# A change to a kernel

A Trainium2 kernel in Tile for eight cores. Each change is traced through the code before it is run; then its result is given, and at the end why.

## The inputs

From the reference program:

~~~python
kernel_name = 'mk_xattn_ffn_d1_seqx_r4_258176'
~~~

The reference program's inputs, by name, type and shape, before any split over the cores:

~~~text
x: bfloat16 [32, 100, 256]
ctx_1024: bfloat16 [32, 361, 256]
L0_xattn_Wq: bfloat16 [256, 256]
L0_xattn_bq: bfloat16 [256]
L0_xattn_Wk: bfloat16 [256, 256]
L0_xattn_bk: bfloat16 [256]
L0_xattn_Wv: bfloat16 [256, 256]
L0_xattn_bv: bfloat16 [256]
L0_xattn_gamma: bfloat16 [256]
L0_xattn_beta: bfloat16 [256]
L0_ffn_ln_g: bfloat16 [256]
L0_ffn_ln_b: bfloat16 [256]
L0_ffn_rW: bfloat16 [256, 8]
L0_ffn_rb: bfloat16 [8]
L0_ffn_W1: bfloat16 [8, 256, 512]
L0_ffn_b1: bfloat16 [8, 512]
L0_ffn_W2: bfloat16 [8, 512, 256]
L0_ffn_b2: bfloat16 [8, 256]
~~~

## The kernel

This version passes the check below.

~~~python
import itertools
from concourse import mybir
import concourse.bass as bass
from concourse.libnrt import (
    PhysicalAddress,
    get_dma_mask_from_physical,
    logical_to_physical_core_id,
)
F = mybir.ActivationFunctionType
A = mybir.AluOpType
X = mybir.AxisListType.X
BF = mybir.dt.bfloat16
F32 = mybir.dt.float32
I32 = mybir.dt.int32
EPS = 1e-5
NB, SQ, SK, D, H, DH, E, HF = 4, 100, 361, 256, 16, 16, 8, 512
T = NB * SQ
KW = 368
CORES = ("core_a", "core_b", "hbm")
def input_shard_spec():
    return {"x": (CORES, None, None), "ctx_1024": (CORES, None, None)}
def rows(t):
    return t[:].flatten_outer_dims()
def to_rank0(arm):
    rank = arm.logical % 8
    dst = logical_to_physical_core_id(arm.logical - rank, arm.node_id_4 & 1, trn_type="TRN2")
    pa = PhysicalAddress.from_phys(dst)
    assert pa.rid == arm.pa.rid
    masks = []
    for r in range(1, 8):
        src = logical_to_physical_core_id(arm.logical - rank + r, arm.node_id_4 & 1, trn_type="TRN2")
        masks.append(get_dma_mask_from_physical(src, dst))
    incs = sum(bin(m).count("1") for m in masks)
    return rank, pa, masks[rank - 1] if rank else 0, incs
def kernel(tc, ins, outs):
    nc = tc.nc
    with (
        tc.sbuf_pool(name="const", bufs=1) as cp,
        tc.sbuf_pool(name="work", bufs=2) as wk,
        tc.psum_pool(name="ps_st", bufs=2) as ps_st,
        tc.psum_pool(name="ps_mm", bufs=3) as ps_mm,
        tc.psum_pool(name="ps_av", bufs=1) as ps_av,
        tc.manual_schedule(engines={mybir.EngineType.Pool}),
    ):
        fast_path(tc, nc, ins, outs, cp, wk, ps_st, ps_mm, ps_av)
def fast_path(tc, nc, ins, outs, cp, wk, ps_st, ps_mm, ps_av):
    x = cp.tile([128, NB, D], BF, name="x")
    xin = rows(ins["x"])
    cT = [cp.tile([128, 2, KW], BF, name=f"cT{b}") for b in range(NB)]
    starts = [0, SK, 2 * SK, NB * SK - KW]
    ctx = rows(ins["ctx_1024"])
    wn = {n: cp.tile([128, 2, D], BF, name="wn" + n) for n in "qkv"}
    def load_x(b):
        n = 4 if b < NB - 1 else 3
        nc.sync.dma_start(out=x[0:32 * n, b, :], in_=bass.AP(tensor=xin.tensor, offset=b * SQ * D, ap=[[25 * D, n], [D, 32], [1, D]]))
        if n == 3:
            nc.sync.dma_start(out=x[96:121, b, :], in_=xin[NB * SQ - 25:NB * SQ, :])
            nc.sync.dma_start(out=x[121:128, b, :], in_=xin[0:7, :])
    def load_c(b):
        nc.sync.dma_start_transpose(out=cT[b][:], in_=ctx[starts[b]:starts[b] + KW, :])
    def load_w(n, eng):
        eng.dma_start(out=wn[n][:], in_=ins["L0_xattn_W" + n][:].rearrange("(c p) i -> p c i", p=128))
    vq = cp.tile([2, 128], BF, name="vq")
    load_x(0)
    load_w("q", nc.scalar)
    load_w("k", nc.scalar)
    load_c(0)
    dum = cp.tile([1, 2], F32, name="dum")
    ones = cp.tile([128, 128], BF, name="ones")
    nc.gpsimd.memset(ones[:], 1.0)
    ident = cp.tile([128, 128], BF, name="ident")
    nc.gpsimd.affine_select(out=ident[:], in_=ones[:], pattern=[[-1, 128]], compare_op=A.is_equal, fill=0.0, base=0, channel_multiplier=1)
    sel = cp.tile([128, 4, 25], BF, name="sel")
    nc.gpsimd.tensor_copy(sel[:], ident[:].rearrange("p (g r) -> p g r", r=32)[:, :, 0:25])
    mh = cp.tile([128, 2 * NB], F32, name="mh")
    nc.gpsimd.memset(mh[:], -0.5)
    mi = cp.tile([128, 4], I32, name="mi")
    nc.gpsimd.iota(mi[:], pattern=[[-16, 4]], base=64, channel_multiplier=1)
    nc.gpsimd.dma_start(out=vq[:], in_=ins["L0_xattn_bq"][:].rearrange("(c p) -> c p", p=128))
    nc.scalar.activation(dum[:], mh[0:1, 0:2], F.Exp)
    mv1 = cp.tile([128, NB, 2], F32, name="mv1")
    rs1 = cp.tile([128, NB], F32, name="rs1")
    dec = cp.tile([128, NB, D], BF, name="dec")
    def ln1(b):
        st = wk.tile([128, 6], F32, name="bst")
        nc.vector.bn_stats(st[:], x[:, b, :])
        nc.vector.bn_aggr(mv1[:, b, :], st[:])
        ve1 = wk.tile([128, 1], F32, name="ve1")
        nc.vector.tensor_scalar(ve1[:], mv1[:, b, 1:2], EPS, None, A.add)
        nc.gpsimd.tensor_tensor(rs1[:, b:b + 1], ve1[:], mh[:, 0:1], A.pow)
        nc.vector.tensor_scalar(dec[:, b, :], x[:, b, :], mv1[:, b, 0:1], rs1[:, b:b + 1], A.subtract, A.mult)
    mand = tc.manual_schedule(engines={mybir.EngineType.DVE})
    mand.__enter__()
    man = tc.manual_schedule(engines={mybir.EngineType.PE, mybir.EngineType.Activation})
    man.__enter__()
    mi2 = cp.tile([128, 4], I32, name="mi2")
    nc.vector.tensor_scalar(mi2[:], mi[:], 63, None, A.bitwise_and)
    mask4 = cp.tile([128, 4], F32, name="mask4")
    nc.vector.tensor_scalar(mask4[:], mi2[:], 16.0, None, A.is_lt)
    mask = cp.tile([128, 4, SQ], BF, name="mask")
    for m in range(4):
        nc.vector.tensor_scalar(mask[:, m, :], ones[:, 0:SQ], mask4[:, m:m + 1], None, A.mult)
    ln1(0)
    load_w("v", nc.sync)
    for b in range(1, NB):
        load_x(b)
        load_c(b)
    bv = cp.tile([128, D], BF, name="bv")
    gam = cp.tile([128, D], BF, name="gam")
    bet = cp.tile([128, D], BF, name="bet")
    rb = cp.tile([SQ, E], BF, name="rb")
    for t, n in ((bv, "L0_xattn_bv"), (bet, "L0_xattn_beta"), (gam, "L0_xattn_gamma"), (rb, "L0_ffn_rb")):
        nc.sync.dma_start(out=t[:], in_=ins[n][:].partition_broadcast(t.shape[0]))
    vr = cp.tile([36, 128], BF, name="vr")
    nc.sync.dma_start(out=vr[32:34, :], in_=ins["L0_ffn_ln_g"][:].rearrange("(c p) -> c p", p=128))
    nc.sync.dma_start(out=vr[34:36, :], in_=ins["L0_ffn_ln_b"][:].rearrange("(c p) -> c p", p=128))
    nc.sync.dma_start(out=vr[0:32, :], in_=ins["L0_ffn_b1"][:].rearrange("e (c p) -> (e c) p", p=128))
    rW = cp.tile([128, 2, E], BF, name="rW")
    nc.sync.dma_start(out=rW[:], in_=ins["L0_ffn_rW"][:].rearrange("(c p) e -> p c e", p=128))
    b2 = cp.tile([E, D], BF, name="b2")
    nc.sync.dma_start(out=b2[:], in_=ins["L0_ffn_b2"][:, :])
    w1 = [cp.tile([128, 4, 2, HF], BF, name=f"w1{h}") for h in range(2)]
    w2 = [cp.tile([128, 4, 4, D], BF, name=f"w2{h}") for h in range(2)]
    for h in range(2):
        es = slice(4 * h, 4 * h + 4)
        nc.sync.dma_start(out=w1[h][:], in_=ins["L0_ffn_W1"][es].rearrange("e (c p) f -> p e c f", p=128))
        nc.sync.dma_start(out=w2[h][:], in_=ins["L0_ffn_W2"][es].rearrange("e (c p) f -> p e c f", p=128))
    wT = {}
    def wtrans(n, eng):
        wT[n] = cp.tile([128, 2, D], BF, name="wT" + n)
        p = ps_mm.tile([128, 2, D], BF, name="mm")
        for i in range(2):
            for o in range(2):
                nc.tensor.transpose(p[:, i, 128 * o:128 * o + 128], wn[n][:, o, 128 * i:128 * i + 128], ident[:])
        eng(wT[n][:], p[:])
    wtrans("q", nc.vector.tensor_copy)
    qv = ps_mm.tile([128, 2], BF, name="mm")
    nc.tensor.transpose(qv[:], vq[:], ident[0:2, 0:2])
    bqT = cp.tile([128, 2], F32, name="bqT")
    nc.scalar.copy(bqT[:], qv[:])
    wtrans("k", nc.scalar.copy)
    vT = cp.tile([128, 36], F32, name="vT")
    b1c = lambda e, c: vT[:, 4 * e + c:4 * e + c + 1]
    bqc = lambda c: bqT[:, c:c + 1]
    lgc = lambda c: vT[:, 32 + c:33 + c]
    lbc = lambda c: vT[:, 34 + c:35 + c]
    def vecs():
        vps = ps_mm.tile([128, 36], BF, name="mm")
        nc.tensor.transpose(vps[:], vr[:], ident[0:36, 0:36])
        nc.vector.tensor_copy(vT[:], vps[:])
    kT = [cp.tile([128, 2, KW], BF, name=f"kT{b}") for b in range(NB)]
    unit = cp.tile([1, 4, 32], BF, name="unit")
    nc.gpsimd.memset(unit[:], 0.0)
    nc.gpsimd.memset(unit[:, :, DH:DH + 1], 1.0)
    va = [cp.tile([128, 3, H, 32], BF, name=f"va{b}") for b in range(NB)]
    for b in range(NB):
        nc.gpsimd.memset(va[b][:, :, :, DH:32], 0.0)
        nc.gpsimd.memset(va[b][:, :, :, DH:DH + 1], 1.0)
    NP = 8
    pts = [cp.tile([128, 3 * 800], BF, name=f"pt{i}") for i in range(NP)]
    io8 = cp.tile([SQ, E], F32, name="io8")
    io8i = cp.tile([SQ, E], I32, name="io8i")
    nc.gpsimd.iota(io8i[:], pattern=[[1, E]], base=0, channel_multiplier=0)
    nc.gpsimd.tensor_copy(io8[:], io8i[:])
    ee = cp.tile([SQ, NB], F32, name="ee")
    nc.gpsimd.memset(ee[:], 2.718281828459045)
    zz = cp.tile([E, 400], BF, name="zz")
    nc.gpsimd.memset(zz[:], 0.0)
    qm = [cp.tile([128, 2, 4, SQ], BF, name=f"qm{b}") for b in range(NB)]
    def qproj(b):
        dps = ps_mm.tile([128, 2, 128], BF, name="mm")
        for c in range(2):
            nc.tensor.transpose(dps[:, c, :], dec[:, b, 128 * c:128 * c + 128], ident[:])
        dT = wk.tile([128, 2, SQ], BF, name="dT")
        nc.vector.tensor_copy(dT[:].rearrange("p c (g r) -> p c g r", r=25), dps[:].rearrange("p c (g r) -> p c g r", r=32)[:, :, :, 0:25])
        yield
        qps = ps_mm.tile([128, 2, SQ], F32, name="mm")
        for o in range(2):
            for c in range(2):
                nc.tensor.matmul(qps[:, o, :], wT["q"][:, c, 128 * o:128 * o + 128], dT[:, c, :], start=c == 0, stop=c == 1)
        qs = wk.tile([128, 2, SQ], BF, name="qs")
        nc.vector.tensor_tensor(qs[:], qps[:], bqT[:].unsqueeze(2).to_broadcast([128, 2, SQ]), A.add)
        nc.vector.tensor_tensor(qm[b][:], qs[:].unsqueeze(2).to_broadcast([128, 2, 4, SQ]), mask[:].unsqueeze(1).to_broadcast([128, 2, 4, SQ]), A.mult)
        yield
    def qmask(b, r, o):
        return qm[b][r, o, :, :]
    rs3s = [cp.tile([128, 2], F32, name=f"rs3{b}") for b in range(NB)]
    def base(b):
        sc = wk.tile([128, 2], F32, name="sc")
        nc.gpsimd.tensor_scalar(sc[:, 0:1], rs3s[b][:, 0:1], 1.0, None, A.add)
        nc.gpsimd.tensor_tensor(sc[:, 1:2], rs3s[b][:, 0:1], mv3[:, b, 0:1], A.mult)
        nc.gpsimd.tensor_scalar(s0[:, b, :], x1[:, b, :], sc[:, 0:1], sc[:, 1:2], A.mult, A.subtract)
    xb = cp.tile([128, NB, D], F32, name="xb")
    x1 = cp.tile([128, NB, D], F32, name="x1")
    mv2 = cp.tile([128, NB, 2], F32, name="mv2")
    mv3 = cp.tile([128, NB, 2], F32, name="mv3")
    rcd = cp.tile([128, NB, H], F32, name="rcd")
    s0 = cp.tile([128, NB, D], BF, name="s0")
    lg = cp.tile([SQ, NB, E], F32, name="lg")
    zT = [cp.tile([128, 2, 2 * SQ], BF, name=f"zT{g}") for g in range(2)]
    def kproj(b):
        for o in range(2):
            kps = ps_mm.tile([128, KW], F32, name="mm")
            for c in range(2):
                nc.tensor.matmul(kps[:], wT["k"][:, c, 128 * o:128 * o + 128], cT[b][:, c, :], start=c == 0, stop=c == 1)
            nc.scalar.copy(kT[b][:, o, :], kps[:])
            yield
    def vproj(b):
        for c3 in range(3):
            vps = ps_mm.tile([128, D], F32, name="mm")
            for c in range(2):
                nc.tensor.matmul(vps[:], cT[b][:, c, 120 * c3:120 * c3 + 128], wT["v"][:, c, :], start=c == 0, stop=c == 1)
            nc.vector.tensor_tensor(va[b][:, c3, :, 0:DH], vps[:].rearrange("p (h d) -> p h d", h=H), bv[:].rearrange("p (h d) -> p h d", h=H), A.add)
            if c3 == 0 and b == NB - 1:
                nc.gpsimd.memset(va[b][0:KW - SK, 0, :, :], 0.0)
            yield
    def krows(b, c3):
        return 120 if c3 < 2 else (121 if b < NB - 1 else 128)
    def score(i):
        b, o, c3 = i // 6, i // 3 % 2, i % 3
        pt = pts[2 * b + o]
        st = ps_st.tile([128, 2, 512], F32, name="st")
        for j in range(2):
            r = slice(64 * j, 64 * j + 64)
            nc.tensor.matmul(st[:, j, 0:400], kT[b][r, o, 120 * c3:120 * c3 + 128], qmask(b, r, o), start=True, stop=True)
        nc.scalar.activation(pt[:, 800 * c3:800 * c3 + 800].rearrange("p (j n) -> p j n", j=2), st[:, :, 0:400], F.Exp)
    avs, tps = {}, {}
    def values(b, o):
        if o == 0:
            avs[b] = ps_av.tile([128, 512], F32, name="av")
            nc.tensor.matmul(avs[b][:, 4 * SQ:512], unit[:].rearrange("p g c -> p (g c)"), ones[0:1, 0:512 - 4 * SQ], start=True, stop=True)
        avp, pt = avs[b], pts[2 * b + o]
        for m in range(4):
            for c3 in range(3):
                k = krows(b, c3)
                for j in range(2):
                    g = 2 * o + j
                    c = 800 * c3 + 400 * j + 100 * m
                    nc.tensor.matmul(avp[32 * g:32 * g + 32, SQ * m:SQ * m + SQ], va[b][0:k, c3, 4 * g + m, :], pt[0:k, c:c + SQ], start=c3 == 0, stop=c3 == 2)
            if m % 2:
                yield
        if o:
            tp = tps[b] = wk.tile([128, H, 32], F32, name="tp")
            nc.vector.transpose(out=tp[:], in_=avp[:].rearrange("p (r j) -> p j r", j=H))
            nc.vector.reciprocal(rcd[:, b, :], tp[:, :, DH])
    def post(b):
        g, gb = divmod(b, 2)
        tp = tps[b]
        yield
        z = wk.tile([128, D], F32, name="z")
        nc.vector.tensor_tensor(z[:].rearrange("q (h d) -> q h d", h=H), tp[:, :, 0:DH], rcd[:, b, :].unsqueeze(2).to_broadcast([128, H, DH]), A.mult)
        r = wk.tile([128, D], F32, name="r")
        nc.vector.tensor_tensor(r[:], z[:], dec[:, b, :], A.add)
        st = wk.tile([128, 6], F32, name="bst")
        nc.vector.bn_stats(st[:], r[:])
        nc.vector.bn_aggr(mv2[:, b, :], st[:])
        ve = wk.tile([128, 1], F32, name="ve")
        nc.vector.tensor_scalar(ve[:], mv2[:, b, 1:2], EPS, None, A.add)
        rs = wk.tile([128, 1], F32, name="rs")
        nc.gpsimd.tensor_tensor(rs[:], ve[:], mh[:, 0:1], A.pow)
        yield
        n = wk.tile([128, D], F32, name="n")
        nc.vector.scalar_tensor_tensor(n[:], r[:], mv2[:, b, 0:1], gam[:], A.subtract, A.mult)
        nc.vector.scalar_tensor_tensor(x1[:, b, :], n[:], rs[:], xb[:, b, :], A.mult, A.add)
        yield
        st = wk.tile([128, 6], F32, name="bst")
        nc.vector.bn_stats(st[:], x1[:, b, :])
        nc.vector.bn_aggr(mv3[:, b, :], st[:])
        ve = wk.tile([128, 2], F32, name="ve3")
        nc.vector.tensor_scalar(ve[:, 0:1], mv3[:, b, 1:2], EPS, None, A.add)
        nc.vector.tensor_scalar(ve[:, 1:2], mv3[:, b, 1:2], 1.0 + EPS, EPS * EPS, A.mult, A.add)
        rs3 = rs3s[b]
        nc.gpsimd.tensor_tensor(rs3[:], ve[:], mh[:, 0:2], A.pow)
        yield
        zn = wk.tile([128, D], BF, name="zn")
        nc.vector.tensor_scalar(zn[:], x1[:, b, :], mv3[:, b, 0:1], rs3[:, 1:2], A.subtract, A.mult)
        yield
        zps = ps_mm.tile([128, 2, 128], BF, name="mm")
        for c in range(2):
            nc.tensor.transpose(zps[:, c, :], zn[:, 128 * c:128 * c + 128], ident[:])
        for c in range(2):
            nc.vector.tensor_scalar(zT[g][:, c, gb * SQ:(gb + 1) * SQ].rearrange("p (g r) -> p g r", r=25), zps[:, c, :].rearrange("p (g r) -> p g r", r=32)[:, :, 0:25], lgc(c), lbc(c), A.mult, A.add)
        yield
        lps = ps_mm.tile([SQ, E], F32, name="mm")
        for c in range(2):
            nc.tensor.matmul(lps[:], zT[g][:, c, gb * SQ:(gb + 1) * SQ], rW[:, c, :], start=c == 0, stop=c == 1)
        nc.vector.tensor_tensor(lg[:, b, :], lps[:], rb[:], A.add)
    wb = [cp.tile([128, 2, E, SQ], BF, name=f"wb{g}") for g in range(2)]
    wrT = [cp.tile([E, 2 * SQ], BF, name=f"wrT{g}") for g in range(2)]
    def route(g):
        bs = slice(2 * g, 2 * g + 2)
        m8 = wk.tile([SQ, 2, 8], F32, name="m8")
        ix = wk.tile([SQ, 2, 8], mybir.dt.uint32, name="ix")
        for i in range(2):
            nc.vector.max(m8[:, i, :], lg[:, 2 * g + i, :])
            nc.vector.max_index(ix[:, i, :], m8[:, i, :], lg[:, 2 * g + i, :])
        dl = wk.tile([SQ, 2], F32, name="dl")
        nc.vector.tensor_tensor(dl[:], m8[:, :, 1], m8[:, :, 0], A.subtract)
        e2 = wk.tile([SQ, 2], F32, name="e2")
        nc.gpsimd.tensor_tensor(e2[:], ee[:, 0:2], dl[:], A.pow)
        yield
        ixf = wk.tile([SQ, 2, 2], F32, name="ixf")
        nc.vector.tensor_copy(ixf[:], ix[:, :, 0:2])
        oh = wk.tile([SQ, 2, 2, E], F32, name="oh")
        for k in range(2):
            nc.vector.tensor_tensor(oh[:, k], io8[:].unsqueeze(1).to_broadcast([SQ, 2, E]), ixf[:, :, k:k + 1].to_broadcast([SQ, 2, E]), A.is_equal)
        dn = wk.tile([SQ, 2], F32, name="dn")
        nc.vector.tensor_scalar(dn[:], e2[:], 1.0, 1e-8, A.add, A.max)
        wt = wk.tile([SQ, 2, 2], F32, name="wt")
        nc.vector.reciprocal(wt[:, :, 0], dn[:])
        nc.vector.tensor_tensor(wt[:, :, 1], wt[:, :, 0], e2[:], A.mult)
        for k in range(2):
            nc.vector.tensor_tensor(oh[:, k], oh[:, k], wt[:, :, k:k + 1].to_broadcast([SQ, 2, E]), A.mult)
        wrt = wk.tile([SQ, 2, E], BF, name="wrt")
        nc.vector.tensor_tensor(wrt[:], oh[:, 0], oh[:, 1], A.add)
        yield
        wps = ps_mm.tile([E, 2, SQ], BF, name="mm")
        for i in range(2):
            nc.tensor.transpose(wps[:, i, :], wrt[:, i, :], ident[0:SQ, 0:SQ])
        nc.vector.tensor_copy(wrT[g][:], wps[:].rearrange("e b t -> e (b t)"))
        for i in range(2):
            yield
            for eh in range(2):
                wps = ps_mm.tile([128, 4, SQ], F32, name="mm")
                for e in range(4):
                    ex = 4 * eh + e
                    nc.tensor.matmul(wps[:, e, :], wrt[:, i, ex:ex + 1].to_broadcast([SQ, 128]), ident[0:SQ, 0:SQ], start=True, stop=True)
                (nc.scalar.copy if g == 0 else nc.vector.tensor_copy)(wb[g][:, i, 4 * eh:4 * eh + 4, :], wps[:])
    mine = [cp.tile([SQ, 2, D], BF, name=f"mine{g}") for g in range(2)]
    N = 2 * SQ
    accs, hids = {}, {}
    def up(k):
        g, e = divmod(k, E)
        hp = ps_st.tile([128, 2, 512], F32, name="st")
        hid = wk.tile([128, 4, N], BF, name="hid")
        for f in range(4):
            for c in range(2):
                nc.tensor.matmul(hp[:, f // 2, N * (f % 2):N * (f % 2) + N], w1[e // 4][:, e % 4, c, 128 * f:128 * f + 128], zT[g][:, c, :], start=c == 0, stop=c == 1)
        for f in range(4):
            nc.scalar.activation(hid[:, f, :], hp[:, f // 2, N * (f % 2):N * (f % 2) + N], F.Gelu, bias=b1c(e, f))
        hids[k] = hid
    def down(k):
        g, e = divmod(k, E)
        if e == 0:
            accs[g] = ps_mm.tile([128, 2, N], F32, name="mm")
            nc.tensor.matmul(accs[g][:], zz[:, 0:128], zz[:], start=True, stop=False, skip_group_check=True)
            for o in range(2):
                nc.tensor.matmul(accs[g][:, o, :], b2[:, 128 * o:128 * o + 128], wrT[g][:], start=False, stop=False, skip_group_check=True)
        hw = wk.tile([128, 4, N], BF, name="hw")
        nc.vector.tensor_tensor(hw[:].rearrange("p f (b t) -> p f b t", b=2), hids[k][:].rearrange("p f (b t) -> p f b t", b=2), wb[g][:, :, e, :].unsqueeze(1).to_broadcast([128, 4, 2, SQ]), A.mult)
        for f in range(4):
            for o in range(2):
                nc.tensor.matmul(accs[g][:, o, :], w2[e // 4][:, e % 4, f, 128 * o:128 * o + 128], hw[:, f, :], start=False, stop=e == E - 1 and f == 3, skip_group_check=True)
    def finish(g):
        oT = wk.tile([128, 2, N], BF, name="oT")
        nc.vector.tensor_copy(oT[:], accs[g][:])
        yield
        fps = ps_mm.tile([SQ, 2, D], F32, name="mm")
        for i in range(2):
            nc.tensor.matmul(fps[:, i, :], sel[:].rearrange("p g r -> p (g r)"), s0[:, 2 * g + i, :], start=True, stop=False)
            for o in range(2):
                nc.tensor.matmul(fps[:, i, 128 * o:128 * o + 128], oT[:, o, i * SQ:(i + 1) * SQ], ident[:], start=False, stop=o == 1)
        nc.vector.tensor_copy(mine[g][:], fps[:])
    every = [cp.tile([SQ, 8, 2 * D], BF, name=f"every{g}") for g in range(2)]
    out_v = outs[0][:].rearrange("(r g b) q d -> g q r b d", r=8, g=2)
    def exchange():
        with tc.collective(replica_groups=[list(range(8))], shared_outs=[e[:] for e in every], sems=2) as cc:
            for arm in tc.SwitchCoreId([mybir.EngineType.Pool, mybir.EngineType.SP], n=512):
                rank, pa, mask_, incs = to_rank0(arm)
                for g in range(2):
                    if rank:
                        cc.remote_dma(every[g][:, rank, :], mine[g][:].rearrange("q b d -> q (b d)"), remote_sem=cc.sems[g], pid=pa.pnc, routing_id=pa.rid, dma_engine_mask=mask_)
                    else:
                        nc.sync.dma_start(out=out_v[g][:, 0], in_=mine[g][:])
                if rank == 0:
                    cc.wait_entry_barrier(synchronizes=[])
                    for g in range(2):
                        cc.wait_inc(cc.sems[g], incs, acquire=[every[g][:, 1:8, :]])
                        for b in range(2):
                            nc.sync.dma_start(out=out_v[g][:, 1:8, b], in_=every[g][:, 1:8, b * D:(b + 1) * D])
    def run(*gens):
        for gen in gens:
            for _ in gen:
                pass
    def vtrans():
        wtrans("v", nc.vector.tensor_copy)
        yield
    run(qproj(0))
    run(kproj(0))
    score(0)
    man.__exit__(None, None, None)
    def feed(b):
        ln1(b)
        yield
        yield from qproj(b)
        yield from kproj(b)
    side = [(0, feed(1)), (0, vtrans()), (0, vproj(0)), (4, feed(2)), (4, values(0, 0)), (7, values(0, 1)), (7, vproj(1)), (8, feed(3)), (10, values(1, 0)),
            (13, values(1, 1)), (13, vproj(2)), (16, values(2, 0)), (16, vproj(3)), (19, values(2, 1))]
    units = (lo for lo, gen in side for _ in itertools.chain([0], gen))
    chains = (0 for gen in (post(0), post(1)) for _ in gen)
    need = next(units, 99)
    for i in range(24):
        if i:
            score(i)
        n = 0
        while n < 3 and need <= i:
            need = next(units, 99)
            n += 1
        if i == 8:
            mand.__exit__(None, None, None)
            vecs()
        if i == 7:
            for b in range(NB):
                nc.gpsimd.tensor_tensor(xb[:, b, :], x[:, b, :], bet[:], A.add)
        if i >= 9:
            with tc.high_priority():
                next(chains, None)
    run(units)
    with tc.high_priority():
        run(chains)
    with tc.high_priority():
        run(route(0))
    up(0)
    up(1)
    base(0)
    base(1)
    late = (0 for gen in (values(3, 0), post(2), values(3, 1), post(3), route(1)) for _ in gen)
    for k in range(2 * E):
        if k == E - 1:
            run(late)
            base(2)
            base(3)
        if 1 < k + 1 < 2 * E:
            up(k + 1)
        for _ in range(4):
            next(late, None)
        down(k)
        if k == E:
            f0 = finish(0)
            next(f0)
        if k == E + 1:
            run(f0)
    run(finish(1))
    exchange()
~~~

## The check

Each version is built for the chip and then run in the instruction-level simulator with its race detector on. The run must end, and the outputs must be finite and agree with the reference within bounds. A version can fail by a data race, a semaphore race, a deadlock, NaN or inf, wrong values, a read of memory that it has not written, or a refusal by the build. The simulator fills memory that was never written with NaN and refuses most reads of bytes that still belong to an earlier tile. Tile gives a tile its slot at its first write; tiles of one tag take their slots in the order in which the code first writes them, while other ready work may be reordered; a deadlock over slots is found when the kernel is built. The race detector takes semaphore waits and drains, with what follows from them, as order. Queue order serves between TensorE's matmuls and transposes, except in the row-tile case below; on another engine it does not order a compute instruction's write after an earlier compute instruction's read, whatever the distance. It also counts as data races, when nothing orders them, two engines on one PSUM bank and 32-partition quadrant, reads included; two matmuls from different row tiles of one tiling mode into one bank and quadrant; and two Pool instructions in which different Q7 cores both read or both write the same 16 partitions, the cores being counted from each operand's start partition. A wait on an engine's compute instruction covers its earlier compute instructions. Most reads of SBUF or PSUM bytes last written under another tensor's name are refused, padding included.

## Change 1, to the kernel above

~~~diff
--- before.py
+++ after.py
@@ -91,6 +91,8 @@
         nc.vector.tensor_scalar(dec[:, b, :], x[:, b, :], mv1[:, b, 0:1], rs1[:, b:b + 1], A.subtract, A.mult)
     mand = tc.manual_schedule(engines={mybir.EngineType.DVE})
     mand.__enter__()
+    wide = cp.tile([128, 512], BF, name="wide")
+    nc.vector.memset(wide[:], 0.0)
     man = tc.manual_schedule(engines={mybir.EngineType.PE, mybir.EngineType.Activation})
     man.__enter__()
     mi2 = cp.tile([128, 4], I32, name="mi2")
@@ -133,6 +135,9 @@
             for o in range(2):
                 nc.tensor.transpose(p[:, i, 128 * o:128 * o + 128], wn[n][:, o, 128 * i:128 * i + 128], ident[:])
         eng(wT[n][:], p[:])
+    warm = ps_st.tile([128, 2, 512], F32, name="st")
+    for i in range(8):
+        nc.tensor.matmul(warm[:, i % 2, :], wide[:, 0:128], wide[:], start=True, stop=True)
     wtrans("q", nc.vector.tensor_copy)
     qv = ps_mm.tile([128, 2], BF, name="mm")
     nc.tensor.transpose(qv[:], vq[:], ident[0:2, 0:2])
@@ -153,19 +158,11 @@
     nc.gpsimd.memset(unit[:], 0.0)
     nc.gpsimd.memset(unit[:, :, DH:DH + 1], 1.0)
     va = [cp.tile([128, 3, H, 32], BF, name=f"va{b}") for b in range(NB)]
-    for b in range(NB):
+    def vinit(b):
         nc.gpsimd.memset(va[b][:, :, :, DH:32], 0.0)
         nc.gpsimd.memset(va[b][:, :, :, DH:DH + 1], 1.0)
     NP = 8
     pts = [cp.tile([128, 3 * 800], BF, name=f"pt{i}") for i in range(NP)]
-    io8 = cp.tile([SQ, E], F32, name="io8")
-    io8i = cp.tile([SQ, E], I32, name="io8i")
-    nc.gpsimd.iota(io8i[:], pattern=[[1, E]], base=0, channel_multiplier=0)
-    nc.gpsimd.tensor_copy(io8[:], io8i[:])
-    ee = cp.tile([SQ, NB], F32, name="ee")
-    nc.gpsimd.memset(ee[:], 2.718281828459045)
-    zz = cp.tile([E, 400], BF, name="zz")
-    nc.gpsimd.memset(zz[:], 0.0)
     qm = [cp.tile([128, 2, 4, SQ], BF, name=f"qm{b}") for b in range(NB)]
     def qproj(b):
         dps = ps_mm.tile([128, 2, 128], BF, name="mm")
@@ -287,6 +284,7 @@
         nc.vector.tensor_tensor(lg[:, b, :], lps[:], rb[:], A.add)
     wb = [cp.tile([128, 2, E, SQ], BF, name=f"wb{g}") for g in range(2)]
     wrT = [cp.tile([E, 2 * SQ], BF, name=f"wrT{g}") for g in range(2)]
+    cst = {}
     def route(g):
         bs = slice(2 * g, 2 * g + 2)
         m8 = wk.tile([SQ, 2, 8], F32, name="m8")
@@ -391,11 +389,22 @@
     man.__exit__(None, None, None)
     def feed(b):
         ln1(b)
+        next(late_pool)()
         yield
         yield from qproj(b)
         yield from kproj(b)
     side = [(0, feed(1)), (0, vtrans()), (0, vproj(0)), (4, feed(2)), (4, values(0, 0)), (7, values(0, 1)), (7, vproj(1)), (8, feed(3)), (10, values(1, 0)),
             (13, values(1, 1)), (13, vproj(2)), (16, values(2, 0)), (16, vproj(3)), (19, values(2, 1))]
+    late_pool = iter([lambda: vinit(1), lambda: vinit(2), lambda: vinit(3)])
+    vinit(0)
+    io8 = cp.tile([SQ, E], F32, name="io8")
+    io8i = cp.tile([SQ, E], I32, name="io8i")
+    nc.gpsimd.iota(io8i[:], pattern=[[1, E]], base=0, channel_multiplier=0)
+    nc.gpsimd.tensor_copy(io8[:], io8i[:])
+    ee = cp.tile([SQ, NB], F32, name="ee")
+    nc.gpsimd.memset(ee[:], 2.718281828459045)
+    zz = cp.tile([E, 400], BF, name="zz")
+    nc.gpsimd.memset(zz[:], 0.0)
     units = (lo for lo, gen in side for _ in itertools.chain([0], gen))
     chains = (0 for gen in (post(0), post(1)) for _ in gen)
     need = next(units, 99)
@@ -406,12 +415,12 @@
         while n < 3 and need <= i:
             need = next(units, 99)
             n += 1
+        if i == 12:
+            for b in range(NB):
+                nc.gpsimd.tensor_tensor(xb[:, b, :], x[:, b, :], bet[:], A.add)
         if i == 8:
             mand.__exit__(None, None, None)
             vecs()
-        if i == 7:
-            for b in range(NB):
-                nc.gpsimd.tensor_tensor(xb[:, b, :], x[:, b, :], bet[:], A.add)
         if i >= 9:
             with tc.high_priority():
                 next(chains, None)
@@ -422,14 +431,12 @@
         run(route(0))
     up(0)
     up(1)
-    base(0)
-    base(1)
     late = (0 for gen in (values(3, 0), post(2), values(3, 1), post(3), route(1)) for _ in gen)
     for k in range(2 * E):
         if k == E - 1:
             run(late)
-            base(2)
-            base(3)
+            for b in range(NB):
+                base(b)
         if 1 < k + 1 < 2 * E:
             up(k + 1)
         for _ in range(4):
~~~

### Trace

1. Hunks in the diff's order.
 - `wide`, a new const tile [128, 512] bf16 (1024 bytes per partition), and a VectorE memset of it.
 - `warm`, a `ps_st` tile under tag `st`, and eight matmuls into its two banks.
 - The va memsets become `vinit(b)`. The writes of `io8`, `io8i`, `ee` and `zz` leave their old place.
 - `cst = {}`, a Python dictionary.
 - `feed` calls `next(late_pool)()`. `late_pool`, `vinit(0)` and the constants now stand after `side`.
 - The four `xb` adds move from `i == 7` to `i == 12`.
 - `base(0)` and `base(1)` move from before the expert loop into `k == E - 1`.

2. `wide`. `nc.vector.memset(wide[:], 0.0)` is traced before the first matmul that reads it, so all 512 columns have a writer under that name. The operands are bf16 in SBUF with 128 stationary columns and 512 moving columns, which is legal. Growth is 1 KiB, and the large tiles (w1 and w2 32 KiB, pts 37.5 KiB, every 16 KiB, va 12 KiB) leave the total far from the roughly 208 KiB available, so a full sum is not needed.

3. `warm`. It is [128, 2, 512] fp32, two banks, and each `warm[:, i % 2, :]` is exactly one 2 KiB bank. `ps_st` still holds 2 slots of 2 banks, `ps_mm` 3 banks and `ps_av` 1, which makes 8. Could its slot never come free? It has no reader, its only accessors are the eight TensorE matmuls, and `score(0)` takes the other slot; `score(1)` reuses warm's slot after those matmuls, earlier in the same TensorE stream. Each matmul has `start=True, stop=True`, so no group stays open. This closes.

4. `vinit`. Trips: `vinit(0)` is traced before the unit loop, and `feed(1)`, `feed(2)`, `feed(3)` each draw one lambda, for va[1], va[2], va[3]. Is any va used before its fill? In `side`, `feed(1)` precedes `vproj(1)`, `feed(2)` precedes `vproj(2)` and `feed(3)` precedes `vproj(3)`. The special memset `va[b][0:KW - SK, 0, :, :]` comes inside `vproj(3)`, after `vinit(3)`. The iterator has three entries for three calls, and `late_pool` is bound before the first `next(units, 99)` can run a generator. Closed by the order of `side`.

5. `io8`, `ee`, `zz`. Their readers are `route` and `down`, called only after the 24-trip loop. They are Python locals bound before those calls, and their writes are traced first. `iota` then `tensor_copy` on Pool touch the same partitions with the same start, so each core reads its own share. No fault.

6. `xb`. Its only writer is `nc.gpsimd.tensor_tensor(xb[:, b, :], x[:, b, :], bet[:], A.add)`, and its reader is in `post`: `nc.vector.scalar_tensor_tensor(x1[:, b, :], n[:], rs[:], xb[:, b, :], A.mult, A.add)`. Question: on which trip does `post(0)` reach that line?

7. First check that `post(0)` really starts at i = 9, which needs `tps[0]`. Items of `units`: feed(1) 1 + 5 = 6, vtrans 2, vproj(0) 4, so 12 at level 0. feed(2) 6 and values(0, 0) 3 at level 4 bring 21. values(0, 1) gives items 22 to 24 at level 7, and its tail, which sets `tps[0]`, runs when item 25 is fetched. One item is fetched before the loop and up to three per trip: 4 after i = 0, 13 after i = 3, 22 after i = 6, 25 after i = 7. So `tps[0]` exists at i = 7, and the added line in `feed` carries no new yield.

8. Now the chain, one `next(chains, None)` per trip from `if i >= 9:`.
 - i = 9: `tp = tps[b]`, first yield.
 - i = 10: `z`, `r`, the statistics and the `rs` power, second yield.
 - i = 11: `n`, then `x1[:, 0, :]` reading `xb[:, 0, :]`, third yield.
 - i = 12: the block `if i == 12:` writes xb[:, 0] to xb[:, 3]; only then the chain takes its fourth piece.
 - The last pieces of post(0) fall at i = 14 and 15, and post(1) starts after them, so only batch 0 is early.

9. Could the scheduler put the write ahead of the read anyway? Dependencies follow traced accesses. At i = 11 the read has no earlier writer of `xb`, so it gets no data dependency. The write traced at i = 12 is a write after that read and must wait for it. VectorE being out of manual scheduling from i = 8 changes nothing, and `tc.high_priority()` only pulls the reader forward. The order is thus fixed the wrong way round on every schedule.

10. What does the read meet? `xb` is a const tile with its own name and no write before that instruction, and a tile takes its slot at its first write. The read therefore takes bytes nothing has written under that name. Before the change the write stood at i = 7, four trips ahead. Pool is not deadlocked: the `rs` power at i = 10 precedes the xb adds in Pool's order and does not depend on them.

11. `base`. It now runs at k = 7 after `run(late)`, so rs3s, mv3 and x1 of all four batches are traced by then. `finish(0)` reads `s0` from k = 8 (its first `next` only copies `oT`) and k = 9, after the four bases. `sc` has two slots and the Pool reads release each in turn. Nothing fails here.

12. Weighing. One fault stands: batch 0's residual reads `xb` at i = 11 while its sole write is traced at i = 12. It is certain, since the trace order itself sets it. NaN downstream would be a consequence of the same read, and a builder complaint would concern the same unwritten tile. The forecast is a failure as a read of memory never written.

Verdict before the run: it reads memory that it has not written, or goes out of bounds (chance of passing: 3 in 100).

### Result

The version read memory that it had not written, or went out of bounds.

~~~text
concourse.bass_interp.WorkerFailure: Worker process crashed during simulation: 1 (exit code 1), 2 (exit code 1), 3 (exit code 1), 4 (exit code 1), 5 (exit code 1), 6 (exit code 1), 7 (exit code 1), 8 (exit code 1)
Worker 1 raised RuntimeError: Attempt to read data for sbuf tensor xb_250 (id: 70) accessed memory that's uninitialized
(The other workers' errors are in this exception's `raised`, and on stderr.)
~~~

## Trying a fix

Steps 8 to 10 found it: the uninitialized SBUF tensor `xb_250` (id 70), reported by worker 1, is `xb`, read at i = 11 but filled at i = 12. The fill must precede that chain step; trip 11 is the latest place, keeping the adds late.

~~~diff
--- before.py
+++ after.py
@@ -416,5 +416,5 @@
             need = next(units, 99)
             n += 1
-        if i == 12:
+        if i == 11:
             for b in range(NB):
                 nc.gpsimd.tensor_tensor(xb[:, b, :], x[:, b, :], bet[:], A.add)
~~~

In trip 11 the four adds are now traced before `next(chains, None)`, so the `x1` line has a Pool write to wait for. The `rs` power of i = 10 stays ahead in Pool order and no cycle arises. Space is unchanged. What remains is a hidden fault: `warm` gives its banks to the 64-row matmuls of `score(1)` without a reader, though `accs` already mixes 8-row and 128-row matmuls in one bank and passes. Chance of passing: 90 in 100.

The patched version passed the check.

The run confirms that the adds of trip 11, traced ahead of the chain's piece, feed every read of `xb`; the patched version was not run on a chip. The patch cures the fault and adds no order beyond what the reader needs. It gives up one trip of the delay that the change wanted. The pass covers `warm`, the late constants and `base` only together, so no run tested one of them alone. What the forecast called a hidden fault in `warm` was only a risk: the check reported no fault there.

## Why change 1 failed

The rule that decides the case comes from the code's trace order: a write traced later cannot feed an earlier read. The read finds no earlier writer to depend on, and the later write can only wait for it. Before the change, the adds under `if i == 7:` stood ahead of every piece of `chains`, which starts at `if i >= 9:`.

A chip would be harmed too (not run): by the code, batch 0's residual would take whatever SBUF held instead of `x` plus beta.

The trace in hindsight. The forecast was right, by the real cause. Steps 7 and 8 decided it, and their counts hold: 4, 13, 22 and 25 items after i = 0, 3, 6 and 7, and the third piece of `post(0)` at i = 11.

Step 11 is false where it says "`finish(0)` reads `s0` from k = 8": `next(f0)` at k = 8 stops at the yield after the `oT` copy, so `s0` is first read at k = 9. Its conclusion holds.

That the other moves in the change pass the check together is shown by the patched version, which alters only the trip of the `xb` adds.

To carry over. When a fill of a tile moves to a later place in the code, find the first read of the bytes it fills in trace order and check that the fill is still traced earlier. Where a generator advanced piece by piece issues the read, count the trip on which the reading piece is issued.
